# A change to a kernel

A Trainium2 kernel in raw Bass. Each change is traced through the code before it is run; then its result is given, and at the end why.

## The inputs

The reference program's inputs, by name, type and shape:

~~~text
L0_attn_x: float32 [4, 1024, 128]
L0_attn_wq: float32 [128, 128]
L0_attn_wk: float32 [128, 128]
L0_attn_wv: float32 [128, 128]
L0_attn_wo: float32 [128, 128]
L0_attn_bo: float32 [128]
L0_attn_cw1: float32 [16, 32, 1]
L0_attn_cb1: float32 [16, 32]
L0_attn_cw2: float32 [16, 32, 32]
L0_attn_cb2: float32 [16, 32]
L0_attn_cw3: float32 [16, 1, 32]
L0_attn_cb3: float32 [16, 1]
L0_ffn_router_w: float32 [8, 128]
L0_ffn_w1: float32 [8, 128, 512]
L0_ffn_b1: float32 [8, 512]
L0_ffn_w2: float32 [8, 512, 128]
L0_ffn_b2: float32 [8, 128]
L1_attn_Wqkv: float32 [384, 128]
L1_attn_Wout: float32 [128, 128]
L1_attn_alpha: float32 [16, 4]
L1_attn_beta: float32 [16, 4]
L1_ffn_Wqkv: float32 [6, 128, 3072]
L1_ffn_q_scale: float32 [6, 64]
L1_ffn_k_scale: float32 [6, 64]
L1_ffn_Wo: float32 [6, 1024, 128]
L1_ffn_ln_g: float32 [6, 128]
L1_ffn_ln_b: float32 [6, 128]
L1_ffn_W1: float32 [6, 128, 682]
L1_ffn_b1: float32 [6, 682]
L1_ffn_W2: float32 [6, 341, 128]
L1_ffn_b2: float32 [6, 128]
~~~

## The kernel

This version passes the check below. Parts that the changes do not touch are left out, as marked.

~~~python
from contextlib import ExitStack, contextmanager
import numpy as np
import concourse.bass as bass
from concourse import mybir
F32 = mybir.dt.float32
BF16 = mybir.dt.bfloat16
I32 = mybir.dt.int32
ALU = mybir.AluOpType
ACT = mybir.ActivationFunctionType
AX = mybir.AxisListType
P = 128
D = 128
BATCH = 4
SEQ = 1024
NT = BATCH * SEQ // P
# ... lines 16 to 81 left out
def local_attention_stage(nc, y_all, const, dram):
    H, DH, WIN = 16, 8, 7
    PAD = WIN // 2
    WH = WIN * H
    with ExitStack() as ctx:
        def sb(name, shape, dt=F32):
            return ctx.enter_context(nc.sbuf_tensor("a_" + name, shape, dt))
# ... lines 89 to 96 left out
        xin = sb("xin", [P, TB, D])
        xt = sb("xt", [P, SEQ])
        qt = sb("qt", [P, SEQ])
        kt = sb("kt", [P, SEQ + 2 * PAD])
# ... lines 101 to 103 left out
        smax = sb("smax", [P, TB, H])
# ... lines 105 to 128 left out
        xin_ready, xt_turned, xt_ready, q_done, qkv_ready, prod_ready, prod_used, sc_done = (
            sem(s) for s in ("xin_ready", "xt_turned", "xt_ready", "q_done", "qkv_ready", "prod_ready", "prod_used", "sc_done"))
        sc_ready, sub_ready, exp_ready, fw_ready, fw_turned, fwt_ready, spread_done, out_done, stored = (
            sem(s) for s in ("sc_ready", "sub_ready", "exp_ready", "fw_ready", "fw_turned", "fwt_ready", "spread_done", "out_done", "stored"))
        conn_dram = nc.dram_tensor("a_conn_scratch", (WIN, H), F32, kind="Internal").ap()
        with nc.Block() as block:
# ... lines 135 to 194 left out
            def _(eng):
# ... lines 196 to 201 left out
                with eng.Fori(0, BATCH) as b:
                    eng.wait_ge(xt_turned, b + 1)
                    eng.activation(xt[:, :], pa[:].rearrange("p a b -> p (a b)"), ACT.Copy).then_inc(xt_ready, 1)
                    for k, (dst, ps) in enumerate(((qt[:, :], pb), (kt[:, PAD:PAD + SEQ], pc), (vt[:, PAD:PAD + SEQ], pd))):
                        eng.wait_ge(q_done, 3 * b + k + 1)
                        eng.activation(dst, ps[:].rearrange("p a b -> p (a b)"), ACT.Copy,
                                       scale=(float(1.0 / np.float32(np.sqrt(DH))) if k == 0 else 1.0)).then_inc(qkv_ready, 1)
# ... lines 209 to 290 left out
def experts_stage(nc, y_all, const, dram):
    E, HID = 8, 512
    CAP = max(1, int(SEQ * 2.0 / E) + 1)
    HC = HID // P
    with ExitStack() as ctx:
        def sb(name, shape, dt=F32):
            return ctx.enter_context(nc.sbuf_tensor("b_" + name, shape, dt))
# ... lines 298 to 300 left out
        ones = sb("ones", [P, P])
        before = sb("before", [P, P])
        xin = [sb(f"xin{k}", [P, D]) for k in range(2)]
        xt = sb("xt", [P, NT * P])
        score = sb("score", [P, BATCH, E, TB])
        smax = sb("smax", [P, NT])
# ... lines 307 to 317 left out
        total = sb("total", [P, BATCH * E, TB])
        room = sb("room", [P, BATCH * E])
        carry = sb("carry", [P, BATCH * E, TB])
        gates = sb("gates", [P, BATCH * E, TB])
        w1 = [sb(f"w1_{k}", [P, HID]) for k in range(2)]
        w2 = [sb(f"w2_{k}", [P, HC, D]) for k in range(2)]
        b1 = [sb(f"b1_{k}", [P, HC]) for k in range(2)]
# ... lines 325 to 328 left out
        py = [ctx.enter_context(nc.psum_tensor(f"b_py{k}", [P, 4, D], F32)) for k in range(2)]
        pm = [ctx.enter_context(nc.psum_tensor(f"b_pm{k}", [P, 512], F32)) for k in range(2)]
        c_in, ones_ready, xin_ready, turned, xt_ready, routed, logit_ready = (
            sem(s) for s in ("c_in", "ones_ready", "xin_ready", "turned", "xt_ready", "routed", "logit_ready"))
        sub_ready, exp_ready, count_ready, total_ready, eq_ready, rank_ready, ranks_read = (
# ... lines 334 to 342 left out
        with nc.Block() as block:
# ... lines 344 to 425 left out
            def _(eng):
# ... lines 427 to 487 left out
                def step(b, e, m, u, n):
                    eng.wait_ge(w_in[u], (n + 1) * (16 * W_DMAS))
                    for half in range(2):
# ... lines 491 to 494 left out
                        gate = gates[:, bass.ds(m, 1), tiles].rearrange("p a t -> p (a t)").unsqueeze(2).broadcast_to((P, 4, D))
# ... lines 496 to 502 left out
def fourier_attention_stage(nc, y_all, const, dram):
    H, DH = 16, 8
# ... lines 505 to 509 left out
    with ExitStack() as ctx:
        def sb(name, shape, dt=F32):
            return ctx.enter_context(nc.sbuf_tensor("c_" + name, shape, dt))
# ... lines 513 to 521 left out
        xin = sb("xin", [P, TB, D])
# ... lines 523 to 558 left out
        xin_ready, turned, xt_ready, qkv_done, qkv_ready, hi_ready = (
            sem(s) for s in ("xin_ready", "turned", "xt_ready", "qkv_done", "qkv_ready", "hi_ready"))
# ... lines 561 to 573 left out
        with nc.Block() as block:
            @block.sync
            def _(eng):
# ... lines 577 to 590 left out
                with eng.Fori(0, BATCH) as b:
# ... lines 592 to 596 left out
                    for r in range(PARTS):
                        eng.dma_start(qp[8 * r:8 * r + 8, :, :], q_dram[Q_PART[r]].rearrange("(h d) t -> d h t", d=DH)).then_inc(placed, 16)
                        eng.dma_start(kp[8 * r:8 * r + 8, :, :], k_dram[K_PART[r]].rearrange("(h d) t -> d h t", d=DH)).then_inc(placed, 16)
# ... lines 600 to 613 left out
            def _(eng):
# ... lines 615 to 619 left out
                with eng.Fori(0, BATCH) as b:
                    eng.wait_ge(xin_ready, b + 1)
# ... lines 622 to 635 left out
                    def body(g, G, maxima):
                        live = g is not None
# ... lines 638 to 703 left out
            def _(eng):
                eng.wait_ge(f_done, 1)
                eng.activation(kf[:, :], flat(ps[:, 0:2, :]), ACT.Copy).then_inc(f_ready, 1)
                eng.drain()
                eng.activation(kparts[:, 0, :], kf[:, :], ACT.Copy).then_inc(hi_ready, 1)
                eng.wait_ge(zeroed, 1)
                with eng.Fori(0, BATCH) as b:
                    eng.wait_ge(turned, b + 1)
                    eng.activation(xt[:, :], flat(ps[:, 0:2, :]), ACT.Copy).then_inc(xt_ready, 1)
                    for k, (dst, parts) in enumerate(((qf, qparts), (kf, kparts))):
# ... lines 714 to 717 left out
                        eng.activation(dst[:, :], flat(ps[:, 2 + 2 * k:4 + 2 * k, :]), ACT.Copy,
                                       scale=(float(DH) ** -0.5 if k == 0 else 1.0)).then_inc(qkv_ready, 1)
                        eng.drain()
                        eng.activation(parts[:, 0, :], dst[:, :], ACT.Copy).then_inc(hi_ready, 1)
# ... lines 722 to 726 left out
                    def body(g, G, maxima):
                        if g is not None:
                            eng.wait_ge(pv_done, G * N2)
                            eng.activation(vg[:, :, :, 0:DH + 1].rearrange("p t h d -> p t h d"),
                                           ve[:, :, bass.ds(g * GROUP, GROUP), :], ACT.Copy).then_inc(vg_ready, 1)
                            for c in range(N2):
# ... lines 733 to 736 left out
                                eng.activation(pt[c % 4][:, 0:width], ps[:, S2B[c % 4], 0:width], ACT.Exp).then_inc(exp_done, 1)
                    groups(eng, b, body)
                    eng.wait_ge(on_turned, b + 1)
                    eng.activation(ont[:, :], flat(ps[:, 0:2, :]), ACT.Copy).then_inc(ont_ready, 1)
            @block.vector
            def _(eng):
# ... lines 743 to 750 left out
                eng.sem_inc(parts_ready, 1)
                with eng.Fori(0, BATCH) as b:
                    rows = y_all[:, bass.ds(b * TB, TB), :]
                    eng.tensor_copy(xin[:], rows).then_inc(xin_ready, 1)
                    split(qparts, qf, 2 * b + 2)
                    split(kparts, kf, 2 * b + 3)
                    eng.sem_inc(parts_ready, 1)
                    def body(g, G, maxima):
                        live = g is not None
                        for c in range(max(N1 if maxima else 0, N2 + LAG if live else 0)):
                            if maxima and c < N1:
                                hh, (qt, k0, nk, diag) = c // len(S1), S1[c % len(S1)]
                                eng.wait_ge(s1_ready, (G + 1) * N1 + c + 1)
                                eng.tensor_reduce(mx[:, hh, qt, k0 // 512:k0 // 512 + 1], ps[:, S1B[c % 2], 0:nk], AX.X, ALU.max).then_inc(mx_done, 1)
# ... lines 765 to 777 left out
                        if maxima:
                            eng.drain()
                            late = mx[:, :, 4:TB, :]
                            eng.tensor_tensor(late[:, :, :, 0], late[:, :, :, 0], late[:, :, :, 1], ALU.max)
                            eng.drain()
                            eng.tensor_scalar(negm[:, :].rearrange("p (h t) -> p h t", t=TB), mx[:, :, :, 0], -1.0, None, ALU.mult).then_inc(negm_ready, 1)
                            eng.wait_ge(m_turned, G + 2)
                            turned_m = ps[0:GROUP * TB, MB, 0:P]
                            if live:
# ... lines 787 to 794 left out
                    eng.tensor_scalar(rows, ps[:, 2:4, :].rearrange("p a (t d) -> p (a t) d", d=D), 1.0, None, ALU.mult)
                    eng.drain().then_inc(batch_done, 1)
def local_transformer_stage(nc, y_store, x_store, const, dram, x_parked):
    LAYERS, HEADS, DH, WIN = 6, 16, 64, 32
    INNER = HEADS * DH
    FF = int(D * 4 * 2 / 3)
# ... lines 801 to 806 stand in the diff
            return ctx.enter_context(nc.sbuf_tensor("d_" + name, shape, dt))
        sem = ctx.enter_context(stage_semaphores(nc, "d"))
        ident, neg_half = const["ident"], const["neg_half"]
        y_all = token_rows(y_store)
        xs, x1s = x_store, y_store
        wqkv = sb("wqkv", [P, 2, 3 * INNER])
        wo = sb("wo", [P, INNER // P, D])
        w1 = sb("w1", [P, 2 * FF])
        w2 = sb("w2", [P, 3, D])
        xin = [sb(f"xin{p}", [P, P]) for p in range(2)]
        b1 = sb("b1", [P, 2, 6])
        b2 = sb("b2", [P, 2, 1])
        ln_gb = sb("ln_gb", [P, 2, 2])
        qk_scale_rows = sb("qk_scale_rows", [P, 2, 2, DH])
        rot = sb("rot", [P, 2, 2, 2, TB, DH])
        mask = sb("mask", [P, TB, 2 * WIN], BF16)
        ident_b = sb("ident_b", [P, P], BF16)
        keep = sb("keep", [P, TB])
        center = sb("center", [P, P])
        ones = sb("ones", [P, P])
        mean_col = sb("mean_col", [P, 1])
        table_probe = sb("table_probe", [P, 1])
        qk_raw = sb("qk_raw", [P, 2, HEADS, DH])
        qk_sq = sb("qk_sq", [P, 2, HEADS, DH])
        qk_part = [sb(f"qk_part{p}", [P, 2, HEADS, DH]) for p in range(2)]
        qk_swap = sb("qk_swap", [P, 2, HEADS, DH])
        sq_sum = sb("sq_sum", [P, 2 * HEADS])
# ... lines 834 to 849 stand in the diff
        cx = sb("cx", [P, FB])
        cx_sq = sb("cx_sq", [P, FB])
        var_eps = sb("var_eps", [P, 2])
        rstd = sb("rstd", [P, 2])
        rstd_diag = sb("rstd_diag", [P, 2, P])
        xn = sb("xn", [P, FB])
        gate = sb("gate", [P, 3, FB])
        hid = sb("hid", [P, 3, FB])
        ring = [ctx.enter_context(nc.psum_tensor(f"d_ring{k}", [P, 512], F32)) for k in range(3)]
        sp = ctx.enter_context(nc.psum_tensor("d_sp", [P, 2, 8, 2 * WIN], F32))
        op = ctx.enter_context(nc.psum_tensor("d_op", [P, 8, P], F32))
        ff = ctx.enter_context(nc.psum_tensor("d_ff", [P, 2, FB], F32))
        def ff_bank(c):
            return (op[:, 0:4, :].rearrange("p c t -> p (c t)"), op[:, 4:8, :].rearrange("p c t -> p (c t)"), ff[:].rearrange("p a t -> p (a t)"))[c]
# ... lines 864 to 866 left out
        passed, kcarry = sem("passed"), sem("kcarry")
        wo_in, w1_in, w2_in, xin_ready = sem("wo_in"), sem("w1_in"), sem("w2_in"), sem("xin_ready")
        qk_ready, v_ready, t_ready, sq_ready = sem("qk_ready"), sem("v_ready"), sem("t_ready"), sem("sq_ready")
        qk_evac, v_evac, t_evac, cos_done = sem("qk_evac"), sem("v_evac"), sem("t_evac"), sem("cos_done")
        ss_ready, rn_ready, swap_ready, rope_ready = sem("ss_ready"), sem("rn_ready"), sem("swap_ready"), sem("rope_ready")
        s_ready, sub_ready, exp_ready, blocks_ready = sem("s_ready"), sem("sub_ready"), sem("exp_ready"), sem("blocks_ready")
        v_carried, pv_ready, ot_ready, added = sem("v_carried"), sem("pv_ready"), sem("ot_ready"), sem("added")
        rec_ready, pn_ready, band_ready = sem("rec_ready"), sem("pn_ready"), sem("band_ready")
        wo_ready, x1_ready, c_ready, csq_ready, cx_ready, var_done = (
            sem(s) for s in ("wo_ready", "x1_ready", "c_ready", "csq_ready", "cx_ready", "var_done"))
        ve_ready, diag_ready, bc_ready, xn_ready, w1_ready = (
            sem(s) for s in ("ve_ready", "diag_ready", "bc_ready", "xn_ready", "w1_ready"))
        gelu_ready, hid_ready, w2_ready, x2_ready = sem("gelu_ready"), sem("hid_ready"), sem("w2_ready"), sem("x2_ready")
        def layer(n):
            return n // NT
        def parity(n):
            return (n // NT) % 2
        def column(n):
            i = n % NT
            return i * P + i // TB
        def run(eng, slot, layer_start=None, half_way=None):
# ... lines 888 to 911 left out
        with nc.Block() as block:
            @block.sync
            def _(eng):
                for dst, src in ((mask, "d_mask"), (ident_b, "ident_b"), (center, "d_center"), (keep, "d_keep"), (mean_col, "d_mean_col")):
                    eng.dma_start(dst[:], dram[src]).then_inc(tab_in, 16)
                def load(layer, par):
                    one, to = bass.ds(layer, 1), bass.ds(par, 1)
                    eng.dma_start(qk_scale_rows[:].rearrange("p a b d -> p (a b d)"),
                                  dram["d_qk_scale"][one].broadcast_to((P, 4 * DH))).then_inc(rot_in, 16)
                    eng.dma_start(rot[:, to].rearrange("p l a c t d -> p (l a c t d)"), dram["rot_base"].rearrange("p a c t d -> p (a c t d)")).then_inc(rot_in, 16)
                    eng.dma_start(wqkv[:, to, :].rearrange("p l n -> p (l n)"), dram["L1_ffn_Wqkv"][one].rearrange("l d n -> (l d) n")).then_inc(weights_in, 16)
                    eng.dma_start(b1[:, to, :].rearrange("p l c -> p (l c)"), dram["d_b1"][one].rearrange("l p c -> (l p) c")).then_inc(weights_in, 16)
                    eng.dma_start(b2[:, to, :].rearrange("p l c -> p (l c)"), dram["d_b2"][one].rearrange("l p c -> (l p) c")).then_inc(weights_in, 16)
                    eng.dma_start(ln_gb[:, to, :].rearrange("p l c -> p (l c)"), dram["d_ln_gb"][one].rearrange("l p c -> (l p) c")).then_inc(weights_in, 16)
                def load_wo(l):
                    eng.dma_start(wo[:, :, :], dram["L1_ffn_Wo"][bass.ds(l, 1)].rearrange("l (c p) n -> p (l c) n", p=P)).then_inc(wo_in, 16)
                def load_w1(l):
                    eng.dma_start(w1[:, :], dram["L1_ffn_W1"][bass.ds(l, 1)].rearrange("l d n -> (l d) n")).then_inc(w1_in, 16)
                def load_w2(l):
                    one = bass.ds(l, 1)
                    eng.dma_start(w2[:, 0:2, :], dram["L1_ffn_W2"][one, 0:256].rearrange("l (c p) n -> p (l c) n", p=P)).then_inc(w2_in, 16)
                    eng.dma_start(w2[0:FF - 256, 2, :], dram["L1_ffn_W2"][one, 256:FF].rearrange("l p n -> (l p) n")).then_inc(w2_in, 16)
                load(0, 0)
                load_wo(0)
                load_w1(0)
# ... lines 937 to 961 stand in the diff
                    pairs(0, 2, l)
                    eng.wait_ge(wo_ready, (NT // 2) * l)
                    load_wo(l)
                    pairs(2, 3, l)
                    eng.wait_ge(w1_ready, 3 * (NT // 2) * l)
                    load_w1(l)
                    eng.wait_ge(w2_ready, (NT // 2) * l)
                    load_w2(l)
                    if more:
                        eng.wait_ge(x2_ready, (NT // 2) * l)
                        load(l + 1, (l + 1) % 2)
                    pairs(3, 16, l)
# ... lines 974 to 981 stand in the diff
                    eng.wait_ge(tmp_dve, 2 * (b + 1))
                    eng.dma_start(x_store[:, b * SEQ:(b + 1) * SEQ], x_parked[:, b * SEQ:(b + 1) * SEQ]).then_inc(tab_in, 16)
                eng.wait_ge(tab_in, 16 * 9)
                eng.wait_ge(weights_in, 16 * 4 * LAYERS)
            @block.tensor
            def _(eng):
                eng.wait_ge(tab_in, 80)
                for g in range(8):
# ... lines 990 to 992 left out
                    bank = (ring[0][:, :], ring[1][:, :], ff_bank(0), ff_bank(1))[g % 4]
# ... lines 994 to 998 left out
                def layer_start(l):
                    eng.wait_ge(weights_in, (l + 1) * (16 * 4))
                    eng.sem_inc(passed, 1)
                def slot(n, u, k, live):
                    p = u
                    a, s, f, g = live(0), live(1), live(2), live(3)
                    odd, even, late = u == 1 and live(5), u == 0 and live(6), u == 1 and live(7)
                    def qk(c):
                        if c == 1 and f:
                            eng.wait_ge(v_evac, 2 * (n - 1))
# ... lines 1009 to 1012 left out
                    def turn(c):
# ... lines 1014 to 1017 left out
                        elif c == 0 and f:
                            eng.wait_ge(v_evac, 2 * (n - 1))
# ... lines 1020 to 1027 left out
                    def values(c):
                        eng.wait_ge(t_evac, 4 * (n - 1) + 2 * (c + 1))
                        eng.matmul(ring[2 - c][:, :], xin[1 - p][:, :], wqkv[:, bass.ds(par_v, 1), (4 + c) * 512:(5 + c) * 512].rearrange("p l n -> p (l n)"),
                                   start=True, stop=True).then_inc(v_ready, 1)
                    def scores():
# ... lines 1033 to 1040 left out
                        for j in range(8):
                            for o in range(2):
                                r = slice(64 * o, 64 * o + 64)
                                for w in range(4):
                                    mm = eng.matmul(sp[32 * w:32 * w + 32, o, j, :], qt[r, j, 32 * w:32 * w + 32],
                                                    kt[r, j, 32 * w:32 * w + 2 * WIN],
                                                    start=False, stop=True, skip_group_check=True, tile_position=(64 * o, 32 * w))
                        mm.then_inc(s_ready, 1)
                    def attended():
                        eng.wait_ge(band_ready, 128 * (n - 2))
                        eng.wait_ge(ot_ready, n - 3)
                        eng.wait_ge(v_carried, 16 * (n - 3))
                        def place(h):
                            return 64 * (h % 2), 8 * (h % 2) + h // 2
                        for h in range(HEADS):
                            r, at = place(h)
                            eng.matmul(op[r:r + 64, h // 2, :].rearrange("p (w t) -> p w t", t=WIN), v_sb[1 - p][:, h * DH:(h + 1) * DH], band[1 - p][:, :, at, :],
# ... lines 1058 to 1064 stand in the diff
                    if a:
                        par = eng.snap(parity(n))
                        eng.wait_ge(xin_ready, n + 1)
                        qk(0)
                        qk(1)
# ... lines 1070 to 1086 stand in the diff
                        if live(7):
                            eng.wait_ge(x2_ready, k - 2)
                        for c in range(8):
# ... lines 1090 to 1111 stand in the diff
                        for t in range(2):
                            mm = eng.matmul(ff[:, 0, t:t + 1], cx_sq[:, t * P:(t + 1) * P], mean_col[:, :], start=True, stop=True, skip_group_check=True)
                        mm.then_inc(var_done, 1)
                    if even:
                        eng.wait_ge(w1_in, (layer(n - 6) + 1) * 16)
# ... lines 1117 to 1123 stand in the diff
                                                start=True, stop=True, skip_group_check=True)
                            mm.then_inc(w1_ready, 1)
                run(eng, slot, layer_start)
                for g in range(8):
# ... lines 1128 to 1136 left out
            def _(eng):
                for g in range(8):
                    eng.wait_ge(begun, g + 1)
                    bank = (ring[0][:, :], ring[1][:, :], ff_bank(0), ff_bank(1))[g % 4]
                    at = (g // 2) * (SEQ + 1) + (g % 2) * 512
                    eng.activation(xs[0:64, at:at + 512], bank[0:64, :], ACT.Copy).then_inc(begun_act, 1)
                eng.wait_ge(begun_act, 8)
                eng.wait_ge(begun_dve, 8)
                eng.activation(xin[0][:, :], xs[:, 0:P], ACT.Copy).then_inc(xin_ready, 1)
                def layer_start(l):
                    eng.wait_ge(weights_in, (l + 1) * (16 * 4))
                    eng.sem_inc(passed, 1)
# ... lines 1149 to 1155 stand in the diff
                            eng.wait_ge(cos_done, n)
                        eng.wait_ge(qk_ready, 4 * n + c + 1)
                        eng.activation(qk_raw[:, c // 2, 8 * (c % 2):8 * (c % 2) + 8, :].rearrange("p h d -> p (h d)"),
                                       ring[c % 3][:, :], ACT.Copy).then_inc(qk_evac, 1)
                    def square(which):
                        eng.wait_ge(qk_evac, 4 * n + 2 * which + 2)
                        if s:
                            eng.wait_ge(ss_ready, n)
                        eng.activation(qk_sq[:, which].rearrange("p h d -> p (h d)"), qk_raw[:, which].rearrange("p h d -> p (h d)"),
                                       ACT.Square).then_inc(sq_ready, 1)
                    def turned(c):
# ... lines 1167 to 1172 left out
                        eng.activation((qt[:, :, :], kt[:, :, WIN:])[c % 2][:, 4 * half:4 * half + 4, :], src, ACT.Copy).then_inc(t_evac, 1)
                    def attended():
                        eng.wait_ge(pv_ready, n - 2)
                        if live(4) and u == 1:
                            eng.wait_ge(wo_ready, k - 1)
# ... lines 1178 to 1188 stand in the diff
                            if c == 0 and g:
# ... lines 1190 to 1213 stand in the diff
                    if odd:
# ... lines 1215 to 1235 stand in the diff
                        eng.wait_ge(ended, g - 1)
                    at = (g // 2) * (SEQ + 1) + (g % 2) * 512
                    if g == 0:
                        eng.wait_ge(x2_ready, TILES // 2)
                    eng.activation(qk_part[g % 2][0:64].rearrange("p a h d -> p (a h d)")[:, 0:512], xs[0:64, at:at + 512], ACT.Copy).then_inc(tmp_act, 1)
                    if g % 2 == 0:
                        eng.wait_ge(ended, g + 1)
                        eng.activation(y_all[:, 4 * g:4 * g + 4, :], ring[0][:, :].rearrange("p (t d) -> p t d", d=D), ACT.Copy).then_inc(ended_act, 1)
                eng.wait_ge(ended_act, 4)
            @block.vector
            def _(eng):
                eng.memset(ones[:, :], 1.0)
                eng.memset(xs[64:128, 0:4 * (SEQ + 1)].rearrange("p (b c) -> p b c", b=4)[:, :, 0:1], 0.0)
                for g in range(8):
                    eng.wait_ge(begun, g + 1)
                    bank = (ring[0][:, :], ring[1][:, :], ff_bank(0), ff_bank(1))[g % 4]
                    at = (g // 2) * (SEQ + 1) + (g % 2) * 512
                    eng.tensor_copy(xs[64:128, at + 1:at + 513], bank[64:128, :]).then_inc(begun_dve, 1)
                eng.memset(x1s[64:128, 0:4 * (SEQ + 1)].rearrange("p (b c) -> p b c", b=4)[:, :, 0:1], 0.0)
                def tables(l):
                    par = (l + 1) % 2
                    eng.wait_ge(rot_in, (l + 2) * 32)
                    for which in range(2):
                        for cs in range(2):
                            table = rot[:, bass.ds(par, 1), which, cs, :, :].rearrange("p l t d -> p (l t) d")
                            eng.tensor_tensor(table, table, qk_scale_rows[:, which, cs:cs + 1, :].broadcast_to((P, TB, DH)), ALU.mult)
                    eng.drain().then_inc(rot_ready, 1)
                tables(-1)
                def layer_start(l):
                    eng.wait_ge(weights_in, (l + 1) * (16 * 4))
                    eng.sem_inc(passed, 1)
                def slot(n, u, k, live):
                    p = u
                    a, s, f, g = live(0), live(1), live(2), live(3)
                    odd, even, late = u == 1 and live(5), u == 0 and live(6), u == 1 and live(7)
                    halves = ((slice(0, 64), 0), (slice(64, 128), 1))
                    def cosine(which):
                        eng.wait_ge(qk_evac, 4 * n + 2 * which + 2)
                        if which == 0 and f:
                            eng.wait_ge(t_ready, 4 * (n - 1))
# ... lines 1276 to 1286 stand in the diff
                        eng.tensor_reduce(sq_sum[:], qk_sq[:].rearrange("p a h d -> p (a h) d"), AX.X, ALU.add)
                        eng.drain()
                        if s:
# ... lines 1290 to 1336 stand in the diff
                        for r, up in halves:
                            mm = eng.scalar_tensor_tensor(out=xs[r, bass.ds(at + up, FB)], in0=ff[r, 1, :],
# ... lines 1339 to 1348 stand in the diff
                        par_f = eng.snap(parity(n - 6))
                        eng.wait_ge(bc_ready, k - 2)
                        eng.wait_ge(cx_ready, k - 2)
                        eng.tensor_tensor(xn[:, :], cx[:, :], ff[:, 0, :], ALU.mult)
# ... lines 1353 to 1370 stand in the diff
                run(eng, slot, layer_start, tables)
                for g in range(8):
                    if g >= 2:
                        eng.wait_ge(ended, g - 1)
                    at = (g // 2) * (SEQ + 1) + (g % 2) * 512 + 1
                    eng.tensor_copy(qk_part[g % 2][64:128].rearrange("p a h d -> p (a h d)")[:, 0:512], xs[64:128, at:at + 512]).then_inc(tmp_dve, 1)
                    if g % 2 == 1:
                        eng.wait_ge(ended, g + 1)
                        eng.tensor_copy(y_all[:, 4 * g:4 * g + 4, :], ring[1][:, :].rearrange("p (t d) -> p t d", d=D)).then_inc(ended_dve, 1)
# ... lines 1380 to 1386 stand in the diff
                    eng.wait_ge(rot_ready, l + 1)
                    eng.sem_inc(passed, 1)
                def slot(n, u, k, live):
                    a, s, f = live(0), live(1), live(2)
                    even = u == 0 and live(6)
                    if even:
                        eng.wait_ge(ve_ready, k - 2)
                        eng.tensor_tensor(rstd[:, :], var_eps[:, :], neg_half[:, 0:2], ALU.pow)
# ... lines 1395 to 1406 stand in the diff
                            eng.wait_ge(added, n)
                        hd = DH // 2
                        for which in range(2):
                            eng.wait_ge(qk_evac, 4 * n + 2 * which + 2)
                            for out, src in ((0, hd), (hd, 0)):
                                mm = eng.tensor_tensor(qk_swap[:, which, :, out:out + hd], qk_raw[:, which, :, src:src + hd],
                                                       rot[:, bass.ds(par, 1), which, 1, bass.ds(i, 1), out:out + hd].rearrange("p l t d -> p (l t) d").broadcast_to((P, HEADS, hd)),
                                                       ALU.mult)
                        mm.then_inc(swap_ready, 1)
                        eng.wait_ge(ss_ready, n + 1)
# ... lines 1417 to 1422 stand in the diff
    with ExitStack() as ctx:
        def sb(name, shape, dt=F32):
            return ctx.enter_context(nc.sbuf_tensor(name, shape, dt))
        x_store = sb("x_all", [P, NT * D + BATCH])
        y_store = sb("y_all", [P, NT * D + BATCH])
        x_all, y_all = token_rows(x_store), token_rows(y_store)
        x_parked = nc.dram_tensor("x_parked", (P, NT * D), F32, kind="Internal").ap()
# ... lines 1430 to 1451 left out
def tables():
# ... lines 1453 to 1461 left out
    scale = (base[None, :] ** power[:, None]).astype(np.float32)
    cos, sin = np.cos(freqs), np.sin(freqs)
    rb = np.zeros((P, 2, 2, TB, dh), np.float32)
    for which, s in enumerate((scale, np.float32(1.0) / scale)):
# ... lines 1466 to 1478 left out
    keep = np.ones((P, TB), np.float32)
# ... lines 1480 to 1497 left out
def kernel(**inputs):
# ... lines 1499 to 1504 left out
    b1 = np.zeros((6, 2, 3 * P), np.float32)
# ... lines 1506 to 1539 left out
~~~

## The check

Each version is built for the chip and then run in the instruction-level simulator with its race detector on. The run must end, and the outputs must be finite and agree with the reference within bounds. A version can fail by a data race, a semaphore race, a deadlock, NaN or inf, wrong values, a read of memory that it has not written, or a refusal by the build. The simulator fills memory that was never written with NaN and refuses most reads of bytes that still belong to an earlier tile.

## Change 1, to the kernel above

~~~diff
--- before.py
+++ after.py
@@ -801,6 +801,7 @@
     FFC = [(0, 128), (128, 128), (256, FF - 256)]
     TB = SEQ // P
     TILES = LAYERS * NT
+    FFO = [(2,) + FFC[2], (0,) + FFC[0], (1,) + FFC[1]]
     FB = 2 * P
     with ExitStack() as ctx:
         def sb(name, shape, dt=F32):
@@ -834,16 +835,15 @@
         sq_clip = sb("sq_clip", [P, 2 * HEADS])
         rnorm = sb("rnorm", [P, 2 * HEADS])
         v_sb = [sb(f"v{p}", [P, INNER]) for p in range(2)]
-        v_prev = sb("v_prev", [P, INNER])
+        v_prev = [sb(f"v_prev{p}", [P, INNER]) for p in range(2)]
         qt = sb("qt", [P, 8, P])
         kt = sb("kt", [P, 8, WIN + P])
         smax = sb("smax", [P, HEADS])
-        probs = sb("probs", [P, HEADS, 2 * WIN])
+        probs = [sb(f"probs{p}", [P, HEADS, 2 * WIN]) for p in range(2)]
         psum_row = sb("psum_row", [P, HEADS])
         prec = sb("prec", [P, HEADS])
         own_t = sb("own_t", [P, HEADS, WIN])
         prev_t = sb("prev_t", [P, HEADS, WIN])
-        probs_n = sb("probs_n", [P, HEADS, 2 * WIN])
         band = [sb(f"band{p}", [P, 4, HEADS, WIN]) for p in range(2)]
         band_prev = [sb(f"band_prev{p}", [P, HEADS, WIN]) for p in range(2)]
         ot = sb("ot", [P, 8, 2, P])
@@ -937,25 +937,28 @@
                 load_w2(0)
                 eng.wait_ge(zeroed, 1)
                 def slot(n, u, f, g):
-                    if f:
-                        eng.wait_ge(blocks_ready, n - 1)
+                    if g:
+                        eng.wait_ge(blocks_ready, n - 2)
                         eng.sem_inc(passed, 1)
-                        if f == 2:
-                            eng.wait_ge(pv_ready, n - 3)
+                        if g == 2:
+                            eng.wait_ge(pv_ready, n - 4)
                         for w in range(4):
                             r = slice(32 * w, 32 * w + 32)
-                            eng.dma_start(band[u][r, w, :, :], own_t[r, :, :]).then_inc(band_ready, 16)
-                            to = band[u][32 * w - 32:32 * w, w, :, :] if w else band_prev[u][96:128, :, :]
+                            eng.dma_start(band[1 - u][r, w, :, :], own_t[r, :, :]).then_inc(band_ready, 16)
+                            to = band[1 - u][32 * w - 32:32 * w, w, :, :] if w else band_prev[1 - u][96:128, :, :]
                             eng.dma_start(to, prev_t[r, :, :]).then_inc(band_ready, 16)
-                    if g:
-                        eng.wait_ge(pv_ready, n - 2)
-                        eng.dma_start(v_prev[P - WIN:P, :], v_sb[1 - u][P - WIN:P, :]).then_inc(v_carried, 16)
+                    if f:
+                        eng.wait_ge(v_evac, 2 * (n - 1))
+                        if g:
+                            eng.sem_inc(passed, 1)
+                            eng.wait_ge(pv_ready, n - 2)
+                        eng.dma_start(v_prev[u][P - WIN:P, :], v_sb[u][P - WIN:P, :]).then_inc(v_carried, 16)
                 def pairs(lo, hi, l):
                     with eng.Fori(lo, hi) as k:
                         for u in range(2):
-                            slot(l * NT + k * 2 + u, u, 2, True)
+                            slot(l * NT + k * 2 + u, u, True, 2)
                 for n in range(4):
-                    slot(n, n % 2, int(n >= 2), n >= 3)
+                    slot(n, n % 2, n >= 2, int(n >= 3))
                 load(1, 1)
                 pairs(2, 16, 0)
                 def through(l, more):
@@ -974,8 +977,8 @@
                 with eng.Fori(1, LAYERS - 1) as l:
                     through(l, True)
                 through(LAYERS - 1, False)
-                slot(TILES, 0, 2, True)
-                slot(TILES + 1, 1, 2, True)
+                for n in range(TILES, TILES + 3):
+                    slot(n, n % 2, n < TILES + 1, 2)
                 eng.wait_ge(v_carried, 16 * (TILES - 1))
                 for b in range(BATCH):
                     eng.wait_ge(tmp_act, 2 * (b + 1))
@@ -1058,7 +1061,7 @@
                                        start=(h % 8 < 2), stop=False, skip_group_check=True, tile_position=(0, r))
                         for h in range(HEADS):
                             r, at = place(h)
-                            mm = eng.matmul(op[r:r + 64, h // 2, 0:WIN], v_prev[96:128, h * DH:(h + 1) * DH],
+                            mm = eng.matmul(op[r:r + 64, h // 2, 0:WIN], v_prev[p][96:128, h * DH:(h + 1) * DH],
                                             band_prev[1 - p][96:128, at, :],
                                             start=False, stop=True, skip_group_check=True, tile_position=(96, r))
                         mm.then_inc(pv_ready, 1)
@@ -1070,17 +1073,21 @@
                     if a:
                         qk(2)
                         qk(3)
-                    if late:
-                        eng.wait_ge(w2_in, (layer(n - 7) + 1) * 32)
-                        eng.wait_ge(hid_ready, 3 * (k - 2))
-                        for c, (lo, w) in enumerate(FFC):
-                            mm = eng.matmul(ff[:, 1, :], w2[0:w, c, :], hid[0:w, c, :], start=(c == 0), stop=(c == 2))
-                        mm.then_inc(w2_ready, 1)
                     if s:
                         turn(0)
                         turn(1)
                         turn(2)
                         turn(3)
+                        par_v = eng.snap(parity(n - 1))
+                    if even:
+                        eng.wait_ge(diag_ready, k - 2)
+                        eng.matmul(ff[:, 0, :], ones[:, :], rstd_diag[:].rearrange("p u t -> p (u t)"), start=True, stop=True).then_inc(bc_ready, 1)
+                    if late:
+                        eng.wait_ge(w2_in, (layer(n - 7) + 1) * 32)
+                        eng.wait_ge(hid_ready, 3 * (k - 2))
+                        for at, (c, lo, w) in enumerate(FFO):
+                            mm = eng.matmul(ff[:, 1, :], w2[0:w, c, :], hid[0:w, c, :], start=(at == 0), stop=(at == 2))
+                        mm.then_inc(w2_ready, 1)
                     if odd:
                         eng.wait_ge(wo_in, (layer(n - 5) + 1) * 16)
                         eng.wait_ge(ot_ready, n - 3)
@@ -1090,22 +1097,19 @@
                             mm = eng.matmul(ff[:, 0, :], wo[:, c, :], ot[:, c, :, :].rearrange("p u t -> p (u t)"),
                                             start=(c == 0), stop=(c == 7))
                         mm.then_inc(wo_ready, 1)
-                    if u == 0 and g:
-                        attended()
-                    if even:
-                        eng.wait_ge(diag_ready, k - 2)
-                        eng.matmul(ff[:, 0, :], ones[:, :], rstd_diag[:].rearrange("p u t -> p (u t)"), start=True, stop=True).then_inc(bc_ready, 1)
+                    if s and u == 0:
+                        values(0)
+                        values(1)
                     if s:
                         scores()
                     if odd:
                         eng.wait_ge(x1_ready, k - 1)
                         eng.matmul(ff[:, 1, :], center[:, :], x1s[:, bass.ds(eng.snap(column(n - 5)), FB)], start=True, stop=True).then_inc(c_ready, 1)
-                    if u == 1 and g:
-                        attended()
-                    if s:
-                        par_v = eng.snap(parity(n - 1))
+                    if s and u == 1:
                         values(0)
                         values(1)
+                    if g:
+                        attended()
                     if odd:
                         eng.wait_ge(csq_ready, k - 1)
                         eng.wait_ge(cx_ready, k - 1)
@@ -1117,7 +1121,7 @@
                         eng.wait_ge(xn_ready, k - 2)
                         if g:
                             eng.wait_ge(ot_ready, n - 2)
-                        for c, (lo, w) in enumerate(FFC):
+                        for c, lo, w in FFO:
                             bank = ff_bank(c)
                             for part, at in ((1, 0), (0, FB)):
                                 mm = eng.matmul(bank[0:w, at:at + FB], w1[:, part * FF + lo:part * FF + lo + w], xn[:, :],
@@ -1149,7 +1153,7 @@
                 def slot(n, u, k, live):
                     p = u
                     a, s, f, g = live(0), live(1), live(2), live(3)
-                    odd, even = u == 1 and live(5), u == 0 and live(6)
+                    odd, late = u == 1 and live(5), u == 1 and live(7)
                     def raw(c):
                         if c == 0 and s:
                             eng.wait_ge(swap_ready, n)
@@ -1178,11 +1182,12 @@
                         eng.activation(ot[:, :, 1 - p, :], op[:], ACT.Copy).then_inc(ot_ready, 1)
                     def exponent(m):
                         eng.wait_ge(sub_ready, m + 1)
-                        eng.activation(probs[:], probs[:], ACT.Exp, scale=8.0).then_inc(exp_ready, 1)
+                        eng.activation(probs[1 - p][:], probs[1 - p][:], ACT.Exp, scale=8.0).then_inc(exp_ready, 1)
+                    def next_input():
+                        if s:
+                            eng.wait_ge(v_ready, 2 * n)
+                        eng.activation(xin[1 - p][:, :], xs[:, bass.ds(eng.snap(column(n + 1)), P)], ACT.Copy).then_inc(xin_ready, 1)
                     def values():
-                        eng.wait_ge(v_ready, 2 * n)
-                        if live(-1):
-                            eng.activation(xin[1 - p][:, :], xs[:, bass.ds(eng.snap(column(n + 1)), P)], ACT.Copy).then_inc(xin_ready, 1)
                         for c in range(2):
                             if c == 0 and g:
                                 eng.wait_ge(pv_ready, n - 2)
@@ -1190,24 +1195,35 @@
                                 eng.wait_ge(v_carried, 16 * (n - 2))
                             eng.wait_ge(v_ready, 2 * (n - 1) + c + 1)
                             eng.activation(v_sb[1 - p][:, c * 512:(c + 1) * 512], ring[2 - c][:, :], ACT.Copy).then_inc(v_evac, 1)
+                    def gates():
+                        par_f = eng.snap(parity(n - 7))
+                        for at, (c, lo, w) in enumerate(FFO):
+                            eng.wait_ge(w1_ready, 3 * (k - 3) + at + 1)
+                            eng.activation(gate[0:w, c, :], ff_bank(c)[0:w, 0:FB], ACT.Gelu,
+                                           bias=b1[0:w, bass.ds(par_f, 1), 3 + c:4 + c].rearrange("p l c -> p (l c)")).then_inc(gelu_ready, 1)
                     if a:
                         raw(0)
                         raw(1)
-                    if f and u == 1:
-                        exponent(n - 2)
+                        if u == 0:
+                            square(0)
+                    if late:
+                        gates()
                     if a:
-                        square(0)
                         raw(2)
                         raw(3)
+                        if u == 0:
+                            square(1)
                     if s:
                         turned(0)
                         turned(1)
+                    if a and u == 1:
+                        square(0)
+                        square(1)
+                    if s:
                         turned(2)
                         turned(3)
-                    if a:
-                        square(1)
-                    if g and u == 0:
-                        attended()
+                    if live(-1) and u == 0:
+                        next_input()
                     if s:
                         eng.wait_ge(s_ready, n)
                         eng.activation(kt[:, :, 0:WIN], kt[:, :, P:P + WIN], ACT.Copy, scale=keep[:, bass.ds(eng.snap((n - 1) % TB), 1)]).then_inc(kcarry, 1)
@@ -1215,21 +1231,13 @@
                         eng.wait_ge(c_ready, k - 1)
                         eng.activation(cx_sq[:, :], ff[:, 1, :], ACT.Square).then_inc(csq_ready, 1)
                         eng.activation(cx[:, :], ff[:, 1, :], ACT.Copy).then_inc(cx_ready, 1)
-                    if s and u == 1:
-                        exponent(n - 1)
-                    if g and u == 1:
+                    if live(-1) and u == 1:
+                        next_input()
+                    if g:
                         attended()
                     if s:
                         values()
-                    elif live(-1):
-                        eng.activation(xin[1 - p][:, :], xs[:, bass.ds(eng.snap(column(n + 1)), P)], ACT.Copy).then_inc(xin_ready, 1)
-                    if even:
-                        eng.activation(table_probe[:, :], keep[:, 0:1], ACT.Gelu)
-                        par_f = eng.snap(parity(n - 6))
-                        for c, (lo, w) in enumerate(FFC):
-                            eng.wait_ge(w1_ready, 3 * (k - 3) + c + 1)
-                            eng.activation(gate[0:w, c, :], ff_bank(c)[0:w, 0:FB], ACT.Gelu,
-                                           bias=b1[0:w, bass.ds(par_f, 1), 3 + c:4 + c].rearrange("p l c -> p (l c)")).then_inc(gelu_ready, 1)
+                        exponent(n - 1)
                 run(eng, slot, layer_start)
                 for g in range(8):
                     if g >= 2:
@@ -1276,11 +1284,11 @@
                         return eng.tensor_tensor(qk_part[p][:, which], qk_raw[:, which],
                                                  rot[:, bass.ds(par, 1), which, 0, bass.ds(i, 1), :].rearrange("p l t d -> p (l t) d").broadcast_to((P, HEADS, DH)), ALU.mult)
                     def blocks():
-                        eng.wait_ge(pn_ready, n - 1)
-                        if g:
-                            eng.wait_ge(band_ready, 128 * (n - 2))
-                        eng.transpose(own_t[:], probs_n[:, :, WIN:2 * WIN])
-                        eng.transpose(prev_t[:], probs_n[:, :, 0:WIN])
+                        eng.wait_ge(pn_ready, n - 2)
+                        if live(4):
+                            eng.wait_ge(band_ready, 128 * (n - 3))
+                        eng.transpose(own_t[:], probs[1 - p][:, :, WIN:2 * WIN])
+                        eng.transpose(prev_t[:], probs[1 - p][:, :, 0:WIN])
                         eng.drain().then_inc(blocks_ready, 1)
                     def squares():
                         eng.wait_ge(sq_ready, 2 * n + 2)
@@ -1290,47 +1298,46 @@
                             eng.wait_ge(rn_ready, n)
                         eng.tensor_scalar(sq_clip[:, :], sq_sum[:, :], 1e-24, None, ALU.max).then_inc(ss_ready, 1)
                     def rotated():
+                        eng.wait_ge(cos_done, n + 1)
                         eng.wait_ge(swap_ready, n + 1)
                         flat = qk_part[p][:].rearrange("p a h d -> p (a h d)")
                         eng.tensor_tensor(flat, flat, qk_swap[:].rearrange("p a h d -> p (a h d)"), ALU.add)
                         eng.drain().then_inc(added, 1)
                     def centred():
                         eng.wait_ge(s_ready, n)
-                        if f:
-                            eng.wait_ge(pn_ready, n - 1)
+                        if g:
+                            eng.wait_ge(blocks_ready, n - 2)
                         eng.tensor_reduce(smax[:], sp[:].rearrange("p o j k -> p (o j) k"), AX.X, ALU.max)
                         eng.drain()
-                        eng.tensor_tensor(probs[:], sp[:].rearrange("p o j k -> p (o j) k"), smax[:, :].unsqueeze(2).broadcast_to((P, HEADS, 2 * WIN)),
+                        eng.tensor_tensor(probs[1 - p][:], sp[:].rearrange("p o j k -> p (o j) k"), smax[:, :].unsqueeze(2).broadcast_to((P, HEADS, 2 * WIN)),
                                           ALU.subtract).then_inc(sub_ready, 1)
                     if a:
                         par, i = eng.snap(parity(n)), eng.snap(n % TB)
                     def total():
                         eng.wait_ge(exp_ready, n - 1)
-                        eng.tensor_reduce(psum_row[:], probs[:], AX.X, ALU.add)
+                        eng.tensor_reduce(psum_row[:], probs[p][:], AX.X, ALU.add)
                         eng.drain()
                         if g:
                             eng.wait_ge(pn_ready, n - 2)
                         eng.reciprocal(prec[:], psum_row[:]).then_inc(rec_ready, 1)
-                    if f and u == 0:
-                        total()
+                    if g:
+                        blocks()
                     if s:
                         eng.wait_ge(rn_ready, n)
                         heads = qk_part[1 - p][:].rearrange("p a h d -> p (a h) d")
                         eng.tensor_tensor(heads, heads, rnorm[:, :].unsqueeze(2).broadcast_to((P, 2 * HEADS, DH)),
                                           ALU.mult).then_inc(rope_ready, 1)
+                    if f:
+                        total()
                     if late:
                         par_f = eng.snap(parity(n - 7))
-                        for c, (lo, w) in enumerate(FFC):
-                            eng.wait_ge(gelu_ready, 3 * (k - 3) + c + 1)
-                            if c == 0 and live(9):
+                        for at, (c, lo, w) in enumerate(FFO):
+                            eng.wait_ge(gelu_ready, 3 * (k - 3) + at + 1)
+                            if at == 0 and live(9):
                                 eng.wait_ge(w2_ready, k - 3)
                             eng.scalar_tensor_tensor(out=hid[0:w, c, :], in0=ff_bank(c)[0:w, FB:2 * FB],
                                                      scalar=b1[0:w, bass.ds(par_f, 1), c:c + 1].rearrange("p l c -> p (l c)"), in1=gate[0:w, c, :],
                                                      op0=ALU.add, op1=ALU.mult).then_inc(hid_ready, 1)
-                    if f and u == 1:
-                        total()
-                    if a:
-                        cosine(0)
                     if late:
                         at = eng.snap(column(n - 7))
                         eng.wait_ge(w2_ready, k - 2)
@@ -1339,10 +1346,6 @@
                                                           scalar=b2[r, bass.ds(par_f, 1), :].rearrange("p l c -> p (l c)"),
                                                           in1=x1s[r, bass.ds(at + up, FB)], op0=ALU.add, op1=ALU.add)
                         mm.then_inc(x2_ready, 1)
-                    if a:
-                        cosine(1).then_inc(cos_done, 1)
-                    if f:
-                        blocks()
                     if a:
                         squares()
                     if even:
@@ -1353,18 +1356,19 @@
                         eng.drain()
                         gb = ln_gb[:, bass.ds(par_f, 1), :].rearrange("p l c -> p (l c)")
                         eng.tensor_scalar(xn[:, :], xn[:, :], gb[:, 0:1], gb[:, 1:2], ALU.mult, ALU.add).then_inc(xn_ready, 1)
+                    if a:
+                        cosine(0)
+                        cosine(1).then_inc(cos_done, 1)
                     if odd:
                         at = eng.snap(column(n - 5))
                         eng.wait_ge(wo_ready, k - 1)
                         for r, up in halves:
                             mm = eng.tensor_tensor(x1s[r, bass.ds(at + up, FB)], xs[r, bass.ds(at + up, FB)], ff[r, 0, :], ALU.add)
                         mm.then_inc(x1_ready, 1)
-                    if u == 0 and a:
+                    if a:
                         rotated()
                     if s:
                         centred()
-                    if u == 1 and a:
-                        rotated()
                     if odd:
                         eng.wait_ge(var_done, k - 1)
                         eng.tensor_scalar(var_eps[:, :], ff[:, 0, 0:2], 1e-5, None, ALU.add).then_inc(ve_ready, 1)
@@ -1380,7 +1384,7 @@
                 eng.wait_ge(ended_dve, 4)
             @block.gpsimd
             def _(eng):
-                for z in (v_prev[:, :], kt[:, :, 0:WIN], band[0][:], band[1][:]):
+                for z in (v_prev[0][:, :], v_prev[1][:, :], kt[:, :, 0:WIN], band[0][:], band[1][:]):
                     eng.memset(z, 0.0)
                 eng.drain().then_inc(zeroed, 1)
                 def layer_start(l):
@@ -1395,12 +1399,6 @@
                         eng.drain()
                         eng.tensor_tensor(rstd_diag[:], ident[:, :].unsqueeze(1).broadcast_to((P, 2, P)), rstd[:, :].unsqueeze(2).broadcast_to((P, 2, P)),
                                           ALU.mult).then_inc(diag_ready, 1)
-                    if f:
-                        eng.wait_ge(rec_ready, n - 1)
-                        if live(3):
-                            eng.wait_ge(blocks_ready, n - 2)
-                        eng.tensor_tensor(probs_n[:], probs[:], prec[:, :].unsqueeze(2).broadcast_to((P, HEADS, 2 * WIN)),
-                                          ALU.mult).then_inc(pn_ready, 1)
                     if a:
                         par, i = eng.snap(parity(n)), eng.snap(n % TB)
                         if s:
@@ -1417,6 +1415,10 @@
                         if s:
                             eng.wait_ge(rope_ready, n)
                         eng.tensor_tensor(rnorm[:, :], sq_clip[:, :], neg_half[:, 0:2 * HEADS], ALU.pow).then_inc(rn_ready, 1)
+                    if f:
+                        eng.wait_ge(rec_ready, n - 1)
+                        eng.tensor_tensor(probs[u][:], probs[u][:], prec[:, :].unsqueeze(2).broadcast_to((P, HEADS, 2 * WIN)),
+                                          ALU.mult).then_inc(pn_ready, 1)
                 run(eng, slot, layer_start)
 STAGES = (local_attention_stage, experts_stage, fourier_attention_stage, local_transformer_stage,)
 def build(nc, dram, out):
~~~

### Trace

**Step 1. Hunks in order.**
- `FFO` lists the FF chunks as 2, 0, 1.
- `v_prev` and `probs` become pairs; `probs_n` goes.
- Sync `slot`: the band DMAs move to `g` (tile n-3). The `v_prev` carry moves to `f` (tile n-2, buffer `u`), waiting on `v_evac`, then `pv_ready`.
- Sync tail: three slots instead of two.
- Tensor: `v_prev[p]`; new order of the bc, w2, wo, values, scores and attended work; w1 in `FFO` order.
- Scalar: `exponent` on `probs[1 - p]`, `next_input`, and `gates` moved to odd slots.
- Vector: `blocks` under `g`; `total`, `cosine`, `rotated` and `centred` moved.
- GpSimd: two `v_prev` memsets; normalisation in place on `probs[u]`, at the end of the slot.

**Step 2. Space.** `v_prev` adds 4096 bytes per partition, `probs` adds 4096, and `probs_n` returns 4096, so the net is +4096. The printed buffers of this stage come to 172136 bytes, and `x_all` plus `y_all` to 32800, together 204936 against about 212992. Some 8000 bytes remain for `ident`, `neg_half` and other constants, whose sizes are left out. No shortage shows.

**Step 3. `probs`.** Slot 5 (p=1): `centred` and `exponent(4)` use `probs[0]` for tile 4. `total` reads `probs[1]` for tile 3 after `exp_ready` 4. GpSimd scales `probs[1]` after `rec_ready` 4. `blocks` transposes `probs[0]`, tile 2, after `pn_ready` 3. Can `centred` overwrite tile 2 too early? `eng.wait_ge(blocks_ready, n - 2)` asks for 3, reached by this slot's own drain. `prec` is guarded by `pn_ready` n-2. Parities agree.

**Step 4. Band.** Batches run in slots 3 to TILES+2. At slot 5, `blocks_ready` 3 precedes DMAs into `band[0]`, whose last reader was tile 0 in slot 3, covered by `pv_ready` 1. `own_t` is rewritten only after `band_ready` 128(n-3), which is every earlier batch. So one batch is in flight at a time, and `band_ready` 128(n-2) can only mean a complete batch.

**Step 5. FF banks.** `ff` is one bank. Slot 6 (k=3): w1 waits `xn_ready` 1 and `ot_ready` 4, then writes `ff` and both `op` banks. Slot 7 (k=3): `gates` waits `w1_ready` 1, 2, 3 in `FFO` order, and the vector waits `gelu_ready` 1, 2, 3 in the same order. w2 waits `hid_ready` 3, so every reader of `ff` and `op` is finished. wo then waits `x2_ready` 1 before writing `ff[:, 0]`. Slot 7's `attended` writes `op` later on the same queue. The bc matmul waits on diag, which follows the vector's read for `var_eps`. No bank overlap appears. Rewriting `gate` is ordered by the earlier `c_ready`, which follows the vector's reads.

**Step 6. `xin`.** `next_input` overwrites `xin[1 - p]`, last read by `values` of tile n-1. `v_ready` 2n covers both matmuls. Could it deadlock? In even slots tensor issues values before scores, needing only `t_evac`, which scalar has already produced. In odd slots scalar first serves `s_ready` and `c_ready`, in tensor's order.

**Step 7. Other cycles.** Vector slot n waits on GpSimd slot n-1 for `rn_ready` and `pn_ready`. `swap_ready` n+1 needs `qk_evac` and `added` n. GpSimd's last wait, `rec_ready` n-1, is produced before vector's `squares`. Scalar's final `exponent` waits `sub_ready` n, whose producer needs nothing later from scalar. `rotated` gained `cos_done` n+1 for its read of `qk_part`. No cycle shows. Some waits in `scores` and `turn`, and the lines of `run`, are left out.

**Step 8. Carry data.** The carry of tile m runs in slot m+2 into `v_prev[m % 2]`; tile m+1 reads it in slot m+4 as `v_prev[p]`. Slot 5: attended handles tile 2 and reads `v_prev[1]`, tile 1, under `v_carried` 32. The overwrite of `v_prev[1]` by tile 3 in slot 5 waits `pv_ready` 3. Totals: slots 2 to TILES give TILES-1 DMAs, which matches the final wait. Tile 0 reads the zeroed `v_prev[1]` in slot 3, ordered through `zeroed` and the band DMAs.

**Step 9. Can two carries be in flight on `v_carried`?** Before the change, the carry in slot n waited `pv_ready` n-2. That attended step had waited `v_carried` 16(n-3), which was every earlier carry, so only one was outstanding.

Now the count is one tile further on. Slot 4 issues carry 2 (total 48) on sync, and carry 1 (total 32) was issued in slot 3. Carry 2 waits for:
- `v_evac` 6: scalar's slot 3, which waited `v_carried` 16, carry 0 only;
- `pv_ready` 2: tensor's slot 4, which waited `v_carried` 16, again carry 0;
- earlier on the queue, `blocks_ready` 2, whose chain runs through `pn_ready` and `exp_ready` and holds no wait for carry 1.

No wait on `v_carried` 32 precedes the issue of carry 2. Scalar's slot 4 wait, `eng.wait_ge(v_carried, 16 * (n - 2))` = 32, comes after `pv_ready` 2, exactly when carry 2 may be issued. Tensor's slot 5 wait for 32 is exposed too.

**Step 10. Does the queue save it?** Both carries are on sync. The Trainium skill's DMA page says that a DMA's 16 increments come from engines finishing independently, that completion is not FIFO per issuing engine, and that two in-flight DMAs sharing a semaphore can satisfy the earlier threshold early. Here 32 can be 16 + 15 + 1. One indirect chain exists: attended in slot 4 needs the band DMAs queued after carry 1. On the same SDMA engines, their strongly ordered increments would follow carry 1's writes. That depends on every transfer using the same engines and is not a wait on carry 1's semaphore. A detector that follows semaphore edges would see two unordered increments; one that treats a queue as ordered would accept them. The same pattern recurs in every middle slot up to TILES, where carry TILES-2 joins carry TILES-3.

**Step 11. Weighing.** Buffers, banks, counts and cycles close on printed lines. The open place is `v_carried`: waits for 16(n-2) and 16(n-3) while the next carry may already be adding. The forecast is a semaphore race first met in slots 4 and 5. The main doubt is whether the checker orders completions on one DMA queue.

Verdict before the run: it fails with a semaphore race (chance of passing: 40 in 100).

### Result

The version passed the check. It also gave the right result on a Trainium2 chip.

## Why change 1 passed

A near version failed with a data race:

~~~text
RaceCondition: Single-core race (core 0)
READ(d_qk_part0) without proper synchronization with prior op WRITE(d_qk_part0) which is DVE instruction #2301, but this READ is only synchronized with DVE instructions through #2299.
Prior Instruction I-10875 : DVE TensorTensor wait:S[d_qk_evac]>=2 out=[dt.float32@d_qk_part0_set:[[2048, 128], [1, 1024]]] in=[dt.float32@d_qk_raw_set:[[2048, 128], [1, 1024]], dt.float32@d_rot_set:[[4096, 128], [0, 16], [1, 64]]] op=AluOpType.mult 
[cut]
~~~

From that version to this one:

~~~diff
--- before.py
+++ after.py
@@ -1299,4 +1299,5 @@
                         eng.tensor_scalar(sq_clip[:, :], sq_sum[:, :], 1e-24, None, ALU.max).then_inc(ss_ready, 1)
                     def rotated():
+                        eng.wait_ge(cos_done, n + 1)
                         eng.wait_ge(swap_ready, n + 1)
                         flat = qk_part[p][:].rearrange("p a h d -> p (a h d)")
~~~

The riskiest place is `qk_part[p]` on VectorE. `cosine(0)` and `cosine(1)` write it, and `rotated()` reads it on the same engine. Before the change, `squares()` stood between them and its `eng.drain()` ordered the pair. The change puts `squares()` ahead of the two cosines, and in the first slot neither the `odd` block nor anything else separates the cosines from `rotated()`.

The line that keeps it right is `eng.wait_ge(cos_done, n + 1)`. `cosine(1).then_inc(cos_done, 1)` raises the count to n+1. VectorE is a strict FIFO, so that wait covers `cosine(0)` as well. The increment stands earlier on the same engine, so the wait adds no cycle.

The near version lacks only this line. Its message names the write to `d_qk_part0` with `wait:S[d_qk_evac]>=2`, which is `cosine(0)` for n = 0, and says the read is synchronized only through #2299 while the write is #2301. The cut message does not show the reader, but it is likely the in-place add in `rotated()`. `swap_ready` does not help, because it follows GpSimd's work from `qk_raw`.

The deciding rule, from the vector-engine skill page and the message, is that program order does not make a same-engine read-after-write safe.

The trace in hindsight. The forecast was wrong. Step 10 saw the chain that closes step 9 and then discounted it: "That depends on every transfer using the same engines". The printed slices settle that. Each carry and each band DMA spans 32 partitions, so by the skill's DMA page each uses all 16 engines, and a semaphore increment lands only after every earlier write from its engine.

Carry 2 waits `pv_ready` 2. That needs `band_ready` 256, so the slot 4 band batch is complete, and that batch was issued after carry 1. Carry 1's 16 increments have therefore landed before carry 2 is issued, and 32 cannot be 16 + 15 + 1. The same holds for every later pair, so the waits that step 9 calls exposed, the recurrence up to TILES in step 10 and the open place of step 11 are no fault: step 9 followed `pv_ready` 2 only to `v_carried` 16 and left out its `band_ready` wait. The simulator pass agrees for the checker.

Step 7 mentioned the new `cos_done` wait only in passing, under cycles. It did not ask what had ordered the pair before, although the printed move of `squares()` with its `eng.drain()` answers that. Steps 3, 4 and 8 recount correctly.

To carry over. When a block holding a drain moves past a write and its reader on VectorE, check that a semaphore wait or another drain still orders the pair. When two DMAs share a semaphore, follow the indirect waits and work out the engine count from the partition slices before calling it a race.
